# A change to a kernel

A Trainium2 kernel in raw Bass. Each change is traced through the code before it is run; then its result is given, and at the end why.

## The reference

~~~python
import numpy as np
import jax
import jax.numpy as jnp
def _softmax(x, axis=-1):
    return jax.nn.softmax(x, axis=axis)
def _gelu(x):
    return jax.nn.gelu(x, approximate=True)
def _silu(x):
    return jax.nn.silu(x)
def _sigmoid(x):
    return jax.nn.sigmoid(x)
def _layernorm(x, axis=-1, eps=1e-05):
    m = jnp.mean(x, axis=axis, keepdims=True)
    v = jnp.var(x, axis=axis, keepdims=True)
    return (x - m) / jnp.sqrt(v + eps)
def _scatter_add(tgt, idx, src, axis=0):
    return tgt.at[idx].add(src)
def _segment_sum(src, seg, n):
    return jax.ops.segment_sum(src, seg, n)
kernel_name = 'mk_adj_resnorm_d2_adj_r2_647af6'
def setup_inputs(seed: int=0):
    np.random.seed(seed)
    _w = jnp.asarray
    def _rec_inputs():
        import jax
        import jax.numpy as jnp
        _gk = jax.random.key(seed)
        x = -0.000929 + 1 * jax.random.normal(jax.random.fold_in(_gk, 1), (4096, 128), jnp.float32)
        _a = jax.random.bernoulli(jax.random.fold_in(_gk, 2), 0.00390625, (4096, 4096))
        adj = _a.astype(jnp.int32)
        return (x, adj)
    x, adj = _rec_inputs()
    def _L0_gnn_setup():
        import jax, jax.numpy as jnp
        import numpy as np
        from jax import lax
        N = 4096
        D = 128
        CHUNK = 128
        key = jax.random.key(seed)
        k1, k2 = jax.random.split(key)
        x = jax.random.normal(k1, (N, D), dtype=jnp.float32)
        adj = jax.random.randint(k2, (N, N), 0, 2, dtype=jnp.int32)
        return {'x': x, 'adj': adj}
    _L0_gnn_all = _L0_gnn_setup()
    _L0_gnn_in = {k: v for k, v in _L0_gnn_all.items() if k in ()}
    del _L0_gnn_all
    def _L1_gnn_setup():
        import jax, jax.numpy as jnp
        import numpy as np
        N = 4096
        IN = 128
        OUT = 128
        THR = 0.0001
        ALPHA = 0.2
        NEG = -1000000000.0
        key = jax.random.key(seed)
        k1, k2, k3, k4 = jax.random.split(key, 4)
        inp = jax.random.normal(k1, (N, IN), jnp.float32)
        W = jax.random.normal(k2, (IN, OUT), jnp.float32) * (1.414 * np.sqrt(2.0 / (IN + OUT)))
        a = jax.random.normal(k3, (2 * OUT, 1), jnp.float32) * (1.414 * np.sqrt(2.0 / (2 * OUT + 1)))
        adj = jax.random.randint(k4, (N, N), 0, 2, jnp.int32)
        return {'input': inp, 'W': W, 'a': a, 'adj': adj, 'M': N}
    _L1_gnn_all = _L1_gnn_setup()
    _L1_gnn_in = {k: v for k, v in _L1_gnn_all.items() if k in ('W', 'a')}
    del _L1_gnn_all
    return {'x': x, 'adj': adj, 'L1_gnn_W': _L1_gnn_in['W'], 'L1_gnn_a': _L1_gnn_in['a']}
def reference(x, adj, L1_gnn_W, L1_gnn_a):
    import jax
    import jax.numpy as jnp
    def _L0_gnn_ref(x, adj):
        import jax, jax.numpy as jnp
        import numpy as np
        from jax import lax
        N = 4096
        D = 128
        CHUNK = 128
        n, d = x.shape
        neg = jnp.finfo(x.dtype).min
        adj_chunks = adj.reshape(n // CHUNK, CHUNK, n)
        def step(carry, a):
            mask = a != 0
            masked = jnp.where(mask[:, :, None], x[None, :, :], neg)
            m = jnp.max(masked, axis=1)
            has_nbr = jnp.any(mask, axis=1)
            out = jnp.where(has_nbr[:, None], m, jnp.zeros((), x.dtype))
            return (carry, out)
        _, out = lax.scan(step, None, adj_chunks)
        return out.reshape(n, d)
    def _L1_gnn_ref(input, W, a, adj, M):
        import jax, jax.numpy as jnp
        import numpy as np
        N = 4096
        IN = 128
        OUT = 128
        THR = 0.0001
        ALPHA = 0.2
        NEG = -1000000000.0
        h = input @ W
        a_src = a[:OUT, 0]
        a_dst = a[OUT:, 0]
        e = jax.nn.leaky_relu((h[:M] @ a_src)[:, None] + (h @ a_dst)[None, :], negative_slope=ALPHA)
        valid = (adj[:M] > 0) & (h.sum(axis=1) != 0)[None, :]
        att = jax.nn.softmax(jnp.where(valid, e, NEG), axis=1)
        att = jnp.where(valid, att, 0.0)
        L = valid.sum(axis=1).astype(h.dtype)
        top = att.max(axis=1)
        attention = jnp.where(att >= THR, att, 0.0) * L[:, None]
        attention = jnp.where((top > THR)[:, None], attention, 0.0)
        h_prime = attention @ h
        return jax.nn.elu(h[:M] + h_prime)
    x = _layernorm(x + _L0_gnn_ref(x, adj), axis=-1)
    x = _layernorm(x + _L1_gnn_ref(x, L1_gnn_W, L1_gnn_a, adj, 4096), axis=-1)
    return x
_drawn_inputs = setup_inputs
def setup_inputs(seed=0):
    import zlib
    import numpy as np
    out = dict(_drawn_inputs(seed))
    spreads = {}
    factors = {}
    for name, (base, spread) in spreads.items():
        noise = np.random.default_rng([zlib.crc32(name.encode()), seed]).standard_normal(out[name].shape)
        drawn = base * np.exp(spread * noise) if base else spread * noise
        out[name] = jnp.asarray(drawn.astype(out[name].dtype))
    for name, factor in factors.items():
        out[name] = (out[name] * factor).astype(out[name].dtype)
    return out
~~~

## The kernel

This version passes the check below. Parts that the changes do not touch are left out, as marked.

~~~python
from contextlib import ExitStack
import concourse.bass as bass
import concourse.mybir as mybir
ALU = mybir.AluOpType
ACT = mybir.ActivationFunctionType
AX = mybir.AxisListType
F32, BF16, I32, U32 = mybir.dt.float32, mybir.dt.bfloat16, mybir.dt.int32, mybir.dt.uint32
P = 128
N = 4096
D = 128
TILES = N // P
GT = 4
GROUPS = TILES // GT
ROWS = GT * P
SEG = 128
SEGS = N // SEG
PAIRS = SEGS // 2
NONE = SEG - 1
QUARTERS = 4
QUARTER = SEGS // QUARTERS
QPAIRS = QUARTER // 2
PARTS = [(0, 6), (6, 12), (12, 17), (17, 22), (22, 27), (27, 32)]
PART = 6
NPARTS = len(PARTS)
BLOCK = 15
BLOCKS = 10
COUNT, REST, PICKS = BLOCKS, BLOCKS + 1, BLOCKS + 2
CODES = BLOCKS + 3
CODE_UNIT = 512.0
EXPONENT = 0x7F800000
TOPK = 16
LEVELS = 3
LIST = 24
DIRECT = 5
EXTRA = 10
SLOTS = DIRECT + EXTRA
ABSENT = -(2.0 ** 64)
HCOLS = D + 5
ZCOL, TCOL, DCOL, VCOL, SCOL = D, D + 1, D + 2, D + 3, D + 4
HPAD = HCOLS + 1
EPS, THR, ALPHA, NEG = 1e-5, 1e-4, 0.2, -1e9
MARGIN = 1.01
STEEP = 3.0
T_SHIFT = 40.0
D_RANGE, S_RANGE = 24.0, 24.0
CHUNK = 32
CHUNKS = N // CHUNK
DENSE_MAX_STEPS = 6
DENSE_ATTEND_STEPS = 20
CHUNK_STEPS = 2
LATE = [("x1_turn", 1, 3), ("heads", 4, 3), ("prefix", 8, 1), ("route", 9, 2), ("extra_idx", 11, 1),
        ("turned_place", 12, 1), ("acc_turn", 12, 2)]
SPAN = 3
# ... lines 54 to 63 left out
FILL = {use: i for i, use in enumerate(fills())}
FILLS = len(FILL)
class Steps:
    def __init__(self, eng, sem, per, turn):
        self.eng, self.sem, self.per, self.base, self.k = eng, sem, per, turn * per, 0
    def __call__(self, instruction, passed=None):
        self.k += 1
        instruction.then_inc(self.sem, 1)
        self.eng.wait_ge(self.sem, self.base + self.k)
        if passed is not None:
            self.eng.sem_inc(passed, 1)
    def end(self):
        assert self.k == self.per, (self.k, self.per)
class Tally:
    def __init__(self, eng, sem):
        self.eng, self.sem, self.n = eng, sem, 0
    def mark(self, instruction):
        self.n += 1
        instruction.then_inc(self.sem, 1)
        return self.n
    def after(self, n):
        self.eng.wait_ge(self.sem, n)
def build(nc, x, adj, W, a, out, x_tab, adjT, x1_all, h_all, d_all, v_all):
    with ExitStack() as ctx:
        def sb(name, shape, dt=F32):
            return ctx.enter_context(nc.sbuf_tensor(name, shape, dt))
        def ps(name, shape):
            return ctx.enter_context(nc.psum_tensor(name, shape, F32))
        def sem(name):
            return ctx.enter_context(nc.semaphore(name))
        ident = sb("ident", [P, P])
        ones = sb("ones", [P, P])
        before = sb("before", [P, P])
        first = sb("first", [P, P], BF16)
        place_iota = sb("place_iota", [P, P])
# ... lines 99 to 101 left out
        is_source = sb("is_source", [P, 1])
        two_ones = sb("two_ones", [P, P], BF16)
        code_row = sb("code_row", [P, SEGS, CODES], BF16)
        is_row = sb("is_row", [P, 2])
        block_id = sb("block_id", [P, BLOCKS])
        ident_bf = sb("ident_bf", [P, P], BF16)
        codebook = sb("codebook", [P, CODES], BF16)
        taken_book = sb("taken_book", [P, CODES], BF16)
        code_val = sb("code_val", [P, BLOCKS - 1])
        code_base = sb("code_base", [P, CODES])
        code_off = sb("code_off", [P, BLOCKS - 1])
        code_int = sb("code_int", [P, BLOCKS - 1], I32)
        code_in = sb("code_in", [P, BLOCKS - 1])
        seg16 = sb("seg16", [P, SEGS, BLOCKS])
        absent = sb("absent", [P, D])
        w_aug = sb("w_aug", [P, HCOLS])
        ws_rep = sb("ws_rep", [P, P])
        wT = sb("wT", [P, D])
        a3 = sb("a3", [P, 3])
        adj_in = sb("adj_in", [P, QUARTERS, GT, QUARTER * SEG], BF16)
        at = sb("at", [P, SEGS, ROWS], BF16)
        hot = sb("hot", [P, 4, ROWS], BF16)
        x_split = sb("x_split", [P, 3, SEGS, D], BF16)
        acc = sb("acc", [P, 2, ROWS])
        accm = sb("accm", [P, 2, ROWS])
        codes = sb("codes", [P, GT, SEGS, CODES])
        keys2 = sb("keys2", [P, 2, SEGS * BLOCKS])
        rest_count = sb("rest_count", [P, TILES])
        level = sb("level", [P, GT, LEVELS, TOPK])
        level_head = sb("level_head", [P, GT, LEVELS, TOPK], I32)
        expo = sb("expo", [P, GT, LEVELS, TOPK], I32)
        key_int = sb("key_int", [P, GT, TOPK], I32)
        low = sb("low", [P, GT, TOPK], I32)
        seg_of = sb("seg_of", [P, GT, TOPK], I32)
        code_at = sb("code_at", [P, GT, TOPK])
        wide = sb("wide", [P, GT, LEVELS * TOPK])
        wide2 = sb("wide2", [P, GT, LEVELS * TOPK])
# ... lines 139 to 141 left out
        idx = sb("idx", [P, GT, DIRECT], U32)
        idx_extra = sb("idx_extra", [P, EXTRA], U32)
# ... lines 144 to 147 left out
        C = sb("C", [P, GT, P])
        CT = sb("CT", [P, ROWS])
        G = sb("G", [P, 32, D])
# ... lines 151 to 236 left out
        psS = ps("psS", [P, 2, 1024])
# ... lines 238 to 241 left out
        turn_home = psA[:, :].bitcast(BF16).rearrange("p (s i) -> p s i", s=2)
        code_home = psC[:, 0:GT * QUARTER * CODES].rearrange("p (t s c) -> p t s c", t=GT, s=QUARTER)
        psN = [psT, psR]
        consts_pool = sem("consts_pool")
        consts_dve = sem("consts_dve")
        weights_loaded = sem("weights_loaded")
        wT_ready = sem("wT_ready")
        wT_copied = sem("wT_copied")
        wa_ready = sem("wa_ready")
        w_aug_ready = sem("w_aug_ready")
        x_blank = sem("x_blank")
        x_loaded = sem("x_loaded")
        tab_stored = sem("tab_stored")
        split_high = sem("split_high")
        split_rest = sem("split_rest")
        split_mid = sem("split_mid")
        split_rest2 = sem("split_rest2")
        split_low = sem("split_low")
        adj_loaded = [sem(f"adj_loaded{b}") for b in range(QUARTERS)]
        turned = sem("turned")
        at_ready = sem("at_ready")
        at_stored = [sem(f"at_stored{k}") for k in range(QUARTERS)]
        direct_read = sem("direct_read")
        ranked = sem("ranked")
        hot_ready = sem("hot_ready")
        filled = [sem(f"filled{b}") for b in range(2)]
        free = [sem(f"free{b}") for b in range(2)]
        coded = sem("coded")
        codes_copied = sem("codes_copied")
        codes_read = sem("codes_read")
        hot_used = sem("hot_used")
        dve_step = sem("dve_step")
        list_ready = sem("list_ready")
        extra_known = sem("extra_known")
        placed = sem("placed")
        gathered = sem("gathered")
        extra_gathered = sem("extra_gathered")
        extra_ready = sem("extra_ready")
# ... lines 280 to 383 left out
        def wait_fill(eng, use):
            i = FILL[use]
            eng.wait_ge(filled[i % 2], i // 2 + 1)
            return i % 2
        def wait_taken(eng, what, g):
            i = FILL[what, g, 0]
            eng.wait_ge(free[i % 2], i // 2 + 1)
        block = ctx.enter_context(nc.Block())
        @block.sync
        def _(sp):
            def store_quarter(g, k):
                sp.wait_ge(at_ready, g * PAIRS + (k + 1) * QPAIRS)
                sp.dma_start(adjT[g][:, k * QUARTER:(k + 1) * QUARTER, :], at[:, k * QUARTER:(k + 1) * QUARTER, :]
                             ).then_inc(at_stored[k], 16)
            def load_own(g):
                if g:
                    sp.wait_ge(own_used, g)
                sp.dma_start(own[:, :, :], x_g[g]).then_inc(own_loaded, 16)
            def store_x1(g):
                sp.wait_ge(x1_ready, g + 1)
                sp.dma_start(x1_g[g], x1w[:, :, :]).then_inc(x1_stored, 16)
            x_s = x.rearrange("(s p) d -> p s d", p=SEG)
            sp.dma_start(xs[0:96, :, :], x_s[0:96]).then_inc(x_loaded, 16)
            sp.wait_ge(x_blank, 1)
            sp.dma_start(xs[96:112, :, :], x_s[96:112]).then_inc(x_loaded, 16)
            sp.dma_start(xs[112:NONE, :, :], x_s[112:NONE]).then_inc(x_loaded, 16)
            sp.dma_start(w_aug[:, 0:D], W).then_inc(weights_loaded, 16)
            with nc.allow_non_contiguous_dma("two columns of 128"):
                sp.dma_start(a3[:, 0:1], a[D:2 * D, :]).then_inc(weights_loaded, 16)
                sp.dma_start(a3[:, 2:3], a[0:D, :]).then_inc(weights_loaded, 16)
            sp.dma_start(x_tab[1:N + 1, :], x).then_inc(tab_stored, 16)
            sp.wait_ge(consts_dve, 1)
            sp.dma_start(x_tab[0:1, :], absent[0:1, :]).then_inc(tab_stored, 16)
            load_own(0)
            for g in range(GROUPS + SPAN):
                for k in range(QUARTERS):
                    if g < GROUPS:
                        store_quarter(g, k)
                    if k == 0 and 0 <= g - 3 < GROUPS:
                        store_x1(g - 3)
                    if k == 3 and 0 < g - 1 < GROUPS:
                        load_own(g - 1)
            for k in range(QUARTERS):
                sp.wait_ge(at_stored[k], 16 * GROUPS)
            sp.wait_ge(x1_stored, 16 * GROUPS)
            def load_at(q):
                g, k = q // NPARTS, q % NPARTS
                if q >= 5:
                    sp.wait_ge(w_ready, q - 4)
                s0, s1 = PARTS[k]
                sp.dma_start(at_ring[q % 5][:, 0:s1 - s0, :], adjT[g][:, s0:s1, :]).then_inc(at_loaded[q % 5], 16)
            def load_x1(g):
                if g >= 2:
                    sp.wait_ge(x1_used, g - 1)
                sp.dma_start(x1in[:, g % 2, :, :], x1_g[g]).then_inc(x1_loaded[g % 2], 16)
            def store_out(g):
                sp.wait_ge(out_ready, g + 1)
                sp.dma_start(out_g[g], out4[:, g % 2, :, :]).then_inc(out_stored[g % 2], 16)
            sp.wait_ge(coded, GROUPS * QUARTERS)
            for q in range(5):
                load_at(q)
            sp.wait_ge(extra_ready, GROUPS)
            load_x1(0)
            load_x1(1)
# ... lines 448 to 454 left out
            def dense():
                with sp.Fori(0, TILES) as t:
# ... lines 457 to 470 left out
                    sp.sem_inc(sp_passed, 1)
                sp.dma_start(d_rows, d_all.rearrange("n c -> (n c)").partition_broadcast(P)).then_inc(d_rows_loaded, 16)
                sp.dma_start(v_rows, v_all.rearrange("n c -> (n c)").partition_broadcast(P)).then_inc(d_rows_loaded, 16)
                sp.dma_start(h_rows, h_all.rearrange("(t p) d -> p t d", p=P)).then_inc(d_rows_loaded, 16)
                with sp.Fori(0, TILES) as t:
                    sp.dma_start(d_adj, adj_t[t]).then_inc(e_tile_loaded, 16)
# ... lines 477 to 487 left out
        def _(pool):
            def load_adj(g, k):
                if g >= GROUPS:
                    return
                if g:
                    pool.wait_ge(turned, (g - 1) * PAIRS + (k + 1) * QPAIRS)
                pool.dma_start(adj_in[:, k, :, :], adj_g[g][:, :, k * QUARTER * SEG:(k + 1) * QUARTER * SEG]
                               ).then_inc(adj_loaded[k], 16)
            load_adj(0, 0)
            pool.iota(before[:, :], [[-1, P]], base=0, channel_multiplier=1,
                      allow_small_or_imprecise_dtypes=True).then_inc(consts_pool, 1)
            pool.iota(part_id[:, :], [[0, 1]], base=0, channel_multiplier=1,
                      allow_small_or_imprecise_dtypes=True).then_inc(consts_pool, 1)
            pool.iota(code_val[:, :], [[-BLOCK, BLOCKS - 1]], base=0, channel_multiplier=1,
                      allow_small_or_imprecise_dtypes=True).then_inc(consts_pool, 1)
            pool.iota(block_id[:, :], [[1, BLOCKS]], base=0, channel_multiplier=0,
                      allow_small_or_imprecise_dtypes=True).then_inc(consts_pool, 1)
            pool.iota(seg16[:, :, :], [[16, SEGS], [0, BLOCKS]], base=0, channel_multiplier=0,
                      allow_small_or_imprecise_dtypes=True).then_inc(consts_pool, 1)
            pool.iota(place_iota[:, :], [[1, P]], base=1 - P, channel_multiplier=0,
                      allow_small_or_imprecise_dtypes=True).then_inc(consts_pool, 1)
            pool.iota(row_id[:, :], [[P, TILES]], base=0, channel_multiplier=1,
                      allow_small_or_imprecise_dtypes=True).then_inc(consts_pool, 1)
            for k in range(1, QUARTERS):
                pool.wait_ge(adj_loaded[k - 1], 16)
                load_adj(0, k)
            def gather_direct(g, tiles):
                pool.wait_ge(list_ready, g + 1)
                if g:
                    pool.wait_ge(direct_read, g)
                else:
                    pool.wait_ge(tab_stored, 32)
                for t in tiles:
                    for k in range(DIRECT):
                        pool.indirect_dma_start(
                            out=G[:, k * GT + t, :], out_offset=None, in_=x_tab,
                            in_offset=bass.IndirectOffsetOnAxis(ap=idx[:, t, k:k + 1], axis=0),
                        ).then_inc(gathered, 16)
            def gather_extra(g, ks):
                wait_taken(pool, "extra_idx", g)
                if g:
                    pool.wait_ge(extra_ready, g)
                for k in ks:
                    pool.indirect_dma_start(
                        out=G[:, DIRECT * GT + k, :], out_offset=None, in_=x_tab,
                        in_offset=bass.IndirectOffsetOnAxis(ap=idx_extra[:, k:k + 1], axis=0),
                    ).then_inc(extra_gathered, 16)
            for g in range(GROUPS + 1):
                load_adj(g + 1, 0)
                if g:
                    gather_direct(g - 1, (0, 1))
                load_adj(g + 1, 1)
                if g:
                    gather_direct(g - 1, (2, 3))
                load_adj(g + 1, 2)
                if g:
                    gather_extra(g - 1, range(0, EXTRA // 2))
                load_adj(g + 1, 3)
                if g:
                    gather_extra(g - 1, range(EXTRA // 2, EXTRA))
            pool.wait_ge(ex_listed, 1)
            pool.wait_ge(w_used, GROUPS * NPARTS)
            pool.indirect_dma_start(
                out=ex_adj, out_offset=None, in_=adj,
                in_offset=bass.IndirectOffsetOnAxis(ap=exact_idx[:, 0:1], axis=0)).then_inc(ex_loaded, 16)
            pool.wait_ge(x1_stored, 16 * GROUPS)
            pool.indirect_dma_start(
                out=ex_x1, out_offset=None, in_=x1_all,
                in_offset=bass.IndirectOffsetOnAxis(ap=exact_idx[:, 0:1], axis=0)).then_inc(ex_rows, 16)
            pool.wait_ge(ex_out_ready, 1)
            pool.wait_ge(out_stored[0], 16 * (GROUPS // 2))
            pool.wait_ge(out_stored[1], 16 * (GROUPS // 2))
            pool.indirect_dma_start(
                out=out, out_offset=bass.IndirectOffsetOnAxis(ap=exact_idx[:, 0:1], axis=0),
                in_=ex_out, in_offset=None).then_inc(ex_stored, 16)
            pool.wait_ge(ex_stored, 16)
        @block.scalar
        def _(act):
# ... lines 566 to 570 left out
            def split(k, i):
                s0, s1 = k * QUARTER, (k + 1) * QUARTER
                if i == 1:
                    act.wait_ge(split_rest, k + 1)
                if i == 2:
                    act.wait_ge(split_rest2, k + 1)
                nc.scalar.copy(x_split[:, i, s0:s1, :], xs[:, s0:s1, :]).then_inc((split_high, split_mid, split_low)[i], 1)
# ... lines 578 to 581 left out
            act.wait_ge(consts_pool, 7)
            act.wait_ge(consts_dve, 6)
            def evict(p):
                if p >= GROUPS * PAIRS:
# ... lines 586 to 592 left out
            def heat(g, s):
                n = g * SEGS + s
                act.wait_ge(ranked, n + 1)
                if n >= 4:
                    act.wait_ge(hot_used, n - 3)
                nc.scalar.activation(hot[:, n % 4, :], psR[:, n % 2, :], ACT.Relu, bias=is_none[:, :]).then_inc(hot_ready, 1)
            def copy_codes(q):
                g, k = q // QUARTERS, q % QUARTERS
                act.wait_ge(coded, q + 1)
                if g and k == 0:
                    act.wait_ge(codes_read, g)
                nc.scalar.copy(codes[:, :, k * QUARTER:(k + 1) * QUARTER, :].rearrange("p t s c -> p t (s c)"),
                               psC[:, 0:GT * QUARTER * CODES].rearrange("p (t c) -> p t c", t=GT)).then_inc(codes_copied, 1)
            def turn_place(g):
                b = wait_fill(act, ("turned_place", g, 0))
                nc.scalar.copy(CT[:, :], psS[:, b, 0:ROWS]).then_inc(free[b], 1)
            def deviation(g):
                act.wait_ge(var_ready, g + 1)
                nc.scalar.sqrt(std[:, :], mv[:, :, 1]).then_inc(std_ready, 1)
            def turn_x1(g):
                b = wait_fill(act, ("x1_turn", g, 0))
                nc.scalar.copy(x1T[:, g * ROWS:(g + 1) * ROWS], psS[:, b, 0:ROWS]).then_inc(free[b], 1)
            def save_heads(g):
                b = wait_fill(act, ("heads", g, 0))
                for i in range(2):
                    save = nc.scalar.copy(h_seg[:, g * GT + 2 * i:g * GT + 2 * i + 2, 0:HCOLS],
                                          psS[:, b, i * 512:i * 512 + 2 * HPAD].rearrange("p (t c) -> p t c", c=HPAD)
                                          [:, :, 0:HCOLS])
                save.then_inc(free[b], 1)
            evict(0)
            evict(1)
# ... lines 624 to 650 left out
            def spread_rho(g):
                act.wait_ge(s_spread, g + 1)
                if g >= 2:
                    act.wait_ge(relu_ready, (g - 1) * SEGS)
                nc.scalar.activation(rho[:, g % 2, :], psS[:, 0, 0:ROWS], ACT.Exp, bias=cols[:, 3:4], scale=1.0 - ALPHA
                                     ).then_inc(rho_ready, 1)
# ... lines 657 to 672 left out
            def save_mine(g):
                act.wait_ge(own_h, g + 1)
                for b in range(2):
                    save = nc.scalar.copy(mine[:, 2 * b:2 * b + 2, 0:HCOLS],
                                          psH[b][:, 0:2 * HPAD].rearrange("p (t c) -> p t c", c=HPAD)[:, :, 0:HCOLS])
                save.then_inc(mine_ready, 1)
            def logs(g):
                act.wait_ge(zt_ready, g + 1)
                nc.scalar.activation(lnzt[:, :, :], zt[:, :, :], ACT.Ln, bias=zero1[:, :]).then_inc(lnzt_ready, 1)
            def uexp(g):
                act.wait_ge(neg_ready, g + 1)
                nc.scalar.activation(e4, e4, ACT.Exp, bias=zero1[:, :]).then_inc(uexp_ready, 1)
            def deviation1(g):
                act.wait_ge(var1_ready, g + 1)
                nc.scalar.sqrt(std[:, :], mv[:, :, 1]).then_inc(std1_ready, 1)
# ... lines 688 to 753 left out
        def _(pe):
# ... lines 755 to 769 left out
            def rank(n):
                if n >= GROUPS * SEGS:
                    return
                pe.wait_ge(at_ready, n // 2 + 1)
                if n >= 2:
                    pe.wait_ge(hot_ready, n - 1)
                nc.tensor.matmul(psR[:, n % 2, :], first[:, :], at[:, n % SEGS, :], start=True, stop=True
                                 ).then_inc(ranked, 1)
            def claim(use):
                i = FILL[use]
                if i >= 2:
                    pe.wait_ge(free[i % 2], i // 2)
                return i % 2
            def select(g, s):
# ... lines 784 to 822 left out
            def extra_idx(g):
                b = claim(("extra_idx", g, 0))
                pe.wait_ge(placed, g + 1)
                for t in range(GT):
                    mm = nc.tensor.matmul(psS[:, b, 0:EXTRA], C[:, t, :], listed[:, g % 2, t, DIRECT:SLOTS],
                                          start=(t == 0), stop=(t == GT - 1))
                mm.then_inc(filled[b], 1)
            def turned_place(g):
                b = claim(("turned_place", g, 0))
                for t in range(GT):
                    mm = nc.tensor.transpose(psS[:, b, t * P:(t + 1) * P], C[:, t, :], ident[:, :])
                mm.then_inc(filled[b], 1)
            def route(g):
                b = claim(("route", g, 0))
                pe.wait_ge(extra_ready, g + 1)
                wait_taken(pe, "turned_place", g)
                nc.tensor.matmul(psS[:, b, 0:ROWS], extra_max[:, :], CT[:, :], start=True, stop=True).then_inc(filled[b], 1)
            def acc_turn(g):
                b = claim(("acc_turn", g, 0))
                wait_taken(pe, "route", g)
                for t in range(GT):
                    mm = nc.tensor.transpose(psS[:, b, t * P:(t + 1) * P], accm[:, g % 2, t * P:(t + 1) * P], ident[:, :])
                mm.then_inc(filled[b], 1)
            def x1_turn(g):
                b = claim(("x1_turn", g, 0))
                pe.wait_ge(x1_ready, g + 1)
                for t in range(GT):
                    mm = nc.tensor.transpose(psS[:, b, t * P:(t + 1) * P], x1w[:, t, :], ident[:, :])
                mm.then_inc(filled[b], 1)
            def heads(g):
                b = claim(("heads", g, 0))
                wait_taken(pe, "x1_turn", g)
                for t in range(GT):
                    at_col = t // 2 * 512 + t % 2 * HPAD
                    mm = nc.tensor.matmul(psS[:, b, at_col:at_col + HCOLS], x1T[:, (g * GT + t) * P:(g * GT + t + 1) * P],
                                          w_aug[:, :], start=True, stop=True)
                mm.then_inc(filled[b], 1)
            pe.wait_ge(consts_dve, 8)
            pe.wait_ge(weights_loaded, 48)
            nc.tensor.transpose(psS[:, 0, 0:P], w_aug[:, 0:D], ident[:, :]).then_inc(wT_ready, 1)
# ... lines 863 to 898 left out
            for b in range(2):
                pe.wait_ge(free[b], (FILLS + 1 - b) // 2)
            nc.tensor.matmul(psS[:, 1, 0:3 * P], ones[:, :], spread3[:, :, :].rearrange("p k c -> p (k c)"),
                             start=True, stop=True).then_inc(lim_spread, 1)
            def spread_s(g):
                if g:
                    pe.wait_ge(rho_ready, g)
                else:
                    pe.wait_ge(w_aug_ready, 2)
                nc.tensor.matmul(psS[:, 0, 0:ROWS], ws_rep[:, :], x1T[:, g * ROWS:(g + 1) * ROWS], start=True, stop=True
                                 ).then_inc(s_spread, 1)
# ... lines 910 to 949 left out
            def list_suspects(g):
                pe.wait_ge(suspects_placed, g + 1)
                pe.wait_ge(suspects_taken, 2 * g + 1)
                for t in range(GT):
                    mm = nc.tensor.matmul(psS[:, 1, 8:9], C[:, t, :], row_id[:, g * GT + t:g * GT + t + 1],
                                          start=(t == 0), stop=(t == GT - 1))
                mm.then_inc(suspects_listed, 1)
# ... lines 957 to 982 left out
            def ex_turn(j):
                if j >= 2:
                    pe.wait_ge(ex_wT_ready, j - 1)
                nc.tensor.transpose(psT[:, j % 2, 0:P], ex_w[:, j * SEG:(j + 1) * SEG], ident[:, :]
                                    ).then_inc(ex_w_turned, 1)
            def ex_weigh(j):
                pe.wait_ge(ex_wT_ready, j + 1)
                lhs = ex_wT[:, j % 8 // 4, (j % 4) * P:(j % 4 + 1) * P]
                nc.tensor.matmul(psR[:, 0, 0:D], lhs, h_seg[:, j, 0:D], start=(j == 0), stop=(j == SEGS - 1)
                                 ).then_inc(ex_summed, 1)
# ... lines 993 to 1016 left out
                                              start=(c == 0), stop=(c == TILES - 1))
                    mm.then_inc(e_sum_ready, 1)
            pe.wait_ge(ex_stored, 16)
            pe.wait_ge(flag_ready, 1)
            with pe.If(pe.value_load(flag_int[0:1, 0:1], min_val=0, max_val=1) > 0):
                dense()
        @block.vector
        def _(dve):
            V = nc.vector
            own_t = Tally(dve, dve_step)
            mark, after = own_t.mark, own_t.after
            V.memset(xs[96:P, :, :], ABSENT).then_inc(x_blank, 1)
            V.memset(absent[:, :], ABSENT).then_inc(consts_dve, 1)
            V.memset(ones[:, :], 1.0).then_inc(consts_dve, 1)
            V.memset(a3[:, 1:2], 1.0).then_inc(consts_dve, 1)
            V.memset(two_ones[:, :], 1.0)
            V.memset(minus1[:, :], -1.0)
            V.memset(zero1[:, :], 0.0)
            V.memset(w_aug[:, D:D + 2], 0.0)
            V.memset(base[:, :], 0.0)
            V.memset(exact_row[:, :], 0.0)
            V.memset(suspect[:, :], 0.0)
            V.memset(has_extra[:, :], 0.0)
            V.memset(code_row[:, :, :], 0.0)
            V.memset(code_base[:, COUNT:PICKS], 1.0)
            V.memset(code_base[:, PICKS:CODES], 0.0)
            dve.wait_ge(consts_pool, 7)
            V.tensor_scalar(ident[:, :], before[:, :], 0.0, None, ALU.is_equal).then_inc(consts_dve, 1)
            V.tensor_scalar(is_none[:, :], part_id[:, :], float(NONE), None, ALU.is_equal)
            V.tensor_scalar(is_row[:, 0:1], part_id[:, :], 0.0, None, ALU.is_equal)
            V.tensor_scalar(is_row[:, 1:2], part_id[:, :], 1.0, None, ALU.is_equal)
            V.tensor_scalar(is_source[:, :], part_id[:, :], float(NONE), None, ALU.is_lt).then_inc(consts_dve, 1)
            dve.wait_ge(consts_dve, 5)
            V.tensor_scalar(before[:, :], before[:, :], 0.0, None, ALU.is_lt).then_inc(consts_dve, 1)
            dve.wait_ge(consts_dve, 6)
            V.tensor_copy(ident_bf[:, :], ident[:, :])
            V.tensor_tensor(first[:, 0:NONE], ident[:, 0:NONE], before[:, 0:NONE], ALU.subtract)
            V.tensor_scalar(first[:, NONE:P], before[:, NONE:P], -1.0, None, ALU.mult).then_inc(consts_dve, 1)
            m = mark(V.tensor_scalar(code_off[:, :], code_val[:, :], 0.0, float(BLOCK - 1), ALU.max, ALU.min))
            m5 = mark(V.tensor_scalar(block_id[:, :], block_id[:, :], float(BLOCKS - 2), None, ALU.min))
# ... lines 1057 to 1077 left out
            V.tensor_scalar(taken_book[:, 0:PICKS], code_base[:, 0:PICKS], is_source[:, :], -1.0, ALU.mult, ALU.mult
                            ).then_inc(consts_dve, 1)
            def split_off(k, i):
                s0, s1 = k * QUARTER, (k + 1) * QUARTER
                dve.wait_ge((split_high, split_mid)[i], k + 1)
                V.tensor_tensor(xs[:, s0:s1, :], xs[:, s0:s1, :], x_split[:, i, s0:s1, :], ALU.subtract
                                ).then_inc((split_rest, split_rest2)[i], 1)
# ... lines 1085 to 1091 left out
            def best(g, u):
                b = wait_fill(dve, ("select", g, u))
                if u == 0:
                    if g:
                        after(merge_mark[0])
                    V.tensor_copy(acc_flat, psS[:, b, :]).then_inc(free[b], 1)
                else:
                    dve.wait_ge(free[last_max[0][0]], last_max[0][1])
                    V.tensor_tensor(acc_flat, acc_flat, psS[:, b, :], ALU.max).then_inc(free[b], 1)
                last_max[0] = (b, FILL["select", g, u] // 2 + 1)
            def join(g):
                dve.wait_ge(free[last_max[0][0]], last_max[0][1])
                if g >= 2:
                    i = FILL["acc_turn", g - 2, 0]
                    dve.wait_ge(filled[i % 2], i // 2 + 1)
                merge_mark[0] = mark(V.tensor_tensor(accm[:, g % 2, :], acc[:, 0, :], acc[:, 1, :], ALU.max))
            top_mark = {}
            def count(g):
                dve.wait_ge(codes_copied, (g + 1) * QUARTERS)
                tiles = slice(g * GT, (g + 1) * GT)
                V.tensor_reduce(deg[:, tiles], codes[:, :, :, COUNT], AX.X, ALU.add)
                V.tensor_reduce(rest_count[:, tiles], codes[:, :, :, REST], AX.X, ALU.add)
                V.tensor_reduce(pick_count[:, tiles], codes[:, :, :, PICKS], AX.X, ALU.add)
# ... lines 1115 to 1125 left out
            def decode(g):
                after(top_mark[GT - 1])
                bits = level_head[:, :, :, :]
                def top_bit(l):
                    return mark(V.tensor_scalar(bits[:, :, l, :], level[:, :, l, :].bitcast(I32), EXPONENT, None,
                                                ALU.bitwise_and))
                def less_bit(l):
                    return mark(V.tensor_tensor(level[:, :, l + 1, :], level[:, :, l, :], bits[:, :, l, :].bitcast(F32),
                                                ALU.subtract))
                bit0 = top_bit(0)
                as_int = mark(V.tensor_copy(key_int[:, :, :], level[:, :, 0, :]))
                after(bit0)
                rest1 = less_bit(0)
                after(as_int)
                seg = mark(V.tensor_scalar(seg_of[:, :, :], key_int[:, :, :], 4, 31, ALU.logical_shift_right, ALU.bitwise_and))
                after(rest1)
                bit1 = top_bit(1)
                lows = mark(V.tensor_scalar(low[:, :, :], key_int[:, :, :], 511, None, ALU.bitwise_and))
                after(bit1)
                rest2 = less_bit(1)
                after(seg)
                seg_part = mark(V.tensor_scalar(code_at[:, :, :], seg_of[:, :, :], float(SEG - 16 * BLOCK), 151.0, ALU.mult,
                                                ALU.add))
                after(rest2)
                bit2 = top_bit(2)
                after(seg_part)
                starts = mark(V.scalar_tensor_tensor(out=code_at[:, :, :], in0=low[:, :, :], scalar=float(BLOCK),
                                                     in1=code_at[:, :, :], op0=ALU.mult, op1=ALU.add))
                after(bit2)
                exps = mark(V.tensor_scalar(expo[:, :, :, :], bits, 23, None, ALU.logical_shift_right))
                after(exps)
                sources = mark(V.tensor_tensor(wide[:, :, :].rearrange("p t (l c) -> p t l c", l=LEVELS),
                                               code_at[:, :, :].unsqueeze(2).to_broadcast([P, GT, LEVELS, TOPK]),
                                               expo[:, :, :, :], ALU.subtract))
                after(sources)
                wide_mark[0] = mark(V.scalar_tensor_tensor(
                    out=wide[:, :, :], in0=level[:, :, :, :].rearrange("p t l c -> p t (l c)"), scalar=CODE_UNIT,
                    in1=wide[:, :, :], op0=ALU.is_ge, op1=ALU.mult))
            list_mark = [0]
            def make_lists(g, half):
                lst = listed[:, g % 2, :, :]
                after(list_mark[0] if half else wide_mark[0])
                for r in (range(1, 3) if half else range(1)):
                    src, dst = (wide, wide2) if r % 2 == 0 else (wide2, wide)
                    for t in range(GT):
                        a = mark(V.max(lst[:, t, 8 * r:8 * r + 8], src[:, t, :]))
                    after(a)
                    if r < 2:
                        for t in range(GT):
                            a = mark(V.match_replace(dst[:, t, :], lst[:, t, 8 * r:8 * r + 8], src[:, t, :], 0.0))
                        after(a)
                        list_mark[0] = a
                if not half:
                    return
                if g:
                    dve.wait_ge(gathered, 16 * GT * DIRECT * g)
                V.tensor_scalar(idx[:, :, :], lst[:, :, 0:DIRECT], 0.0, float(N), ALU.max, ALU.min).then_inc(list_ready, 1)
                V.tensor_scalar(has_extra[:, 1:GT + 1], lst[:, :, DIRECT], 0.0, None, ALU.is_gt).then_inc(extra_known, 1)
                a = mark(V.tensor_scalar(junk[:, :, :], lst, 0.0, 0.0, ALU.is_gt, ALU.add,
                                         accum_out=list_sums[:, g, 0:1]))
                after(a)
                mark(V.tensor_scalar(junk[:, :, SLOTS:LIST], lst[:, :, SLOTS:LIST], 0.0, 0.0, ALU.is_gt, ALU.add,
                                     accum_out=list_sums[:, g, 1:2]))
            def place_extras(g):
                b = wait_fill(dve, ("prefix", g, 0))
                V.scalar_tensor_tensor(out=place[:, :], in0=psS[:, b, 0:GT], scalar=float(1 - P), in1=has_extra[:, 1:GT + 1],
                                       op0=ALU.add, op1=ALU.mult).then_inc(free[b], 1)
                wait_taken(dve, "prefix", g)
                if g:
                    i = FILL["turned_place", g - 1, 0]
                    dve.wait_ge(filled[i % 2], i // 2 + 1)
                V.tensor_tensor(C[:, :, :], place_iota[:, :].unsqueeze(1).to_broadcast([P, GT, P]),
                                place[:, :].unsqueeze(2).to_broadcast([P, GT, P]), ALU.is_equal).then_inc(placed, 1)
                mark(V.scalar_tensor_tensor(out=over[:, :], in0=place[:, :], scalar=0.0, in1=has_extra[:, 1:GT + 1],
                                            op0=ALU.is_ge, op1=ALU.mult, accum_out=over_sums[:, g:g + 1]))
            def list_extras(g):
                b = wait_fill(dve, ("extra_idx", g, 0))
                if g:
                    dve.wait_ge(extra_gathered, 16 * EXTRA * g)
                V.tensor_scalar(idx_extra[:, :], psS[:, b, 0:EXTRA], 0.0, float(N), ALU.max, ALU.min).then_inc(free[b], 1)
            def direct_max(g):
                dve.wait_ge(gathered, 16 * GT * DIRECT * (g + 1))
                G2 = G[:, 0:2 * GT, :]
                a = mark(V.tensor_tensor(G2, G2, G[:, 2 * GT:4 * GT, :], ALU.max))
                after(a)
                a = mark(V.tensor_tensor(G[:, 0:GT, :], G[:, 0:GT, :], G[:, GT:2 * GT, :], ALU.max))
                after(a)
                if g:
                    wait_taken(dve, "acc_turn", g - 1)
                V.tensor_tensor(gmax[:, :, :], G[:, 0:GT, :], G[:, 4 * GT:5 * GT, :], ALU.max).then_inc(direct_read, 1)
            def extra_rows(g):
                dve.wait_ge(extra_gathered, 16 * EXTRA * (g + 1))
                at0 = DIRECT * GT
                half = EXTRA // 2
                a = mark(V.tensor_tensor(G[:, at0:at0 + half, :], G[:, at0:at0 + half, :], G[:, at0 + half:at0 + 2 * half, :],
                                         ALU.max))
                after(a)
                a = mark(V.tensor_tensor(G[:, at0:at0 + 2, :], G[:, at0:at0 + 2, :], G[:, at0 + 2:at0 + 4, :], ALU.max))
                after(a)
                a = mark(V.tensor_tensor(G[:, at0, :], G[:, at0, :], G[:, at0 + 1, :], ALU.max))
                after(a)
                V.tensor_tensor(extra_max[:, :], G[:, at0, :], G[:, at0 + 4, :], ALU.max).then_inc(extra_ready, 1)
            def take_route(g):
                b = wait_fill(dve, ("route", g, 0))
                V.tensor_tensor(accm[:, g % 2, :], accm[:, g % 2, :], psS[:, b, 0:ROWS], ALU.max).then_inc(free[b], 1)
            def aggregate(g):
                b = wait_fill(dve, ("acc_turn", g, 0))
                dve.wait_ge(own_loaded, 16 * (g + 1))
                dve.wait_ge(direct_read, g + 1)
                V.tensor_tensor(y[:, :, :], psS[:, b, 0:ROWS].rearrange("p (t d) -> p t d", d=D), gmax[:, :, :], ALU.max
                                ).then_inc(free[b], 1)
                wait_taken(dve, "acc_turn", g)
                V.tensor_tensor(y[:, :, :], y[:, :, :], own[:, :, :], ALU.add).then_inc(own_used, 1)
# ... lines 1239 to 1289 left out
            for b in range(2):
                dve.wait_ge(free[b], (FILLS + 1 - b) // 2)
            V.tensor_reduce(ext3[:, 0:1], h_seg[:, :, DCOL], AX.X, ALU.max)
            V.tensor_reduce(ext3[:, 1:2], h_seg[:, :, DCOL], AX.X, ALU.min)
# ... lines 1294 to 1323 left out
            def num(g, b):
                return psN[g % 2][:, b, 0:2 * HPAD].rearrange("p (t c) -> p t c", c=HPAD)
            def take_sums(g):
# ... lines 1327 to 1342 left out
                dve.wait_ge(u_ready, g + 1)
                V.tensor_scalar(e4, u4, 0.0, None, ALU.min).then_inc(neg_ready, 1)
                V.tensor_scalar(p4, u4, 0.0, None, ALU.max).then_inc(dve_step, 1)
                own_t.n += 1
                return own_t.n
# ... lines 1348 to 1400 left out
            def take_list(g):
                dve.wait_ge(suspects_listed, g + 1)
                V.tensor_tensor(exact_row[:, 0:1], exact_row[:, 0:1], psS[:, 1, 8:9], ALU.add).then_inc(suspects_taken, 1)
# ... lines 1404 to 1446 left out
            dve.wait_ge(ex_u_ready, 1)
            V.tensor_scalar(e4[:, 0, :], u4[:, 0, :], 0.0, None, ALU.min).then_inc(ex_neg_ready, 1)
            a = ex.mark(V.tensor_scalar(p4[:, 0, :], u4[:, 0, :], 0.0, None, ALU.max))
            dve.wait_ge(ex_uexp_ready, 1)
# ... lines 1451 to 1464 left out
            V.tensor_scalar(ex_out, y4[:, 0, :], mv[:, 0, 0:1], rstd[:, 0:1], ALU.subtract, ALU.mult
                            ).then_inc(ex_out_ready, 1)
            def check(i, *args, **kw):
                return mark(V.tensor_scalar(chk[:, i:i + 1], *args, **kw))
            V.tensor_reduce(chk[:, 2:3], pick_count[:, :], AX.X, ALU.add)
# ... lines 1470 to 1496 left out
            def dense_max(t):
# ... lines 1498 to 1521 left out
                step(V.reciprocal(d_rstd, d_std))
                V.tensor_scalar(d_x1, d_y0, d_mv[:, 0:1], d_rstd, ALU.subtract, ALU.mult).then_inc(d_x1_ready, 1)
                step.end()
            def dense_attend(t):
# ... lines 1526 to 1545 left out
                step(V.tensor_tensor(d_u, d_hsum, h_own, ALU.add))
                V.tensor_scalar(d_uneg, d_u, 0.0, None, ALU.min).then_inc(e_neg_ready, 1)
                step(V.tensor_scalar(d_upos, d_u, 0.0, None, ALU.max))
                dve.wait_ge(e_uexp_ready, t + 1)
# ... lines 1550 to 1555 left out
                step(V.reciprocal(d_rstd, d_std))
                V.tensor_scalar(d_x1, d_y0, d_mv[:, 0:1], d_rstd, ALU.subtract, ALU.mult).then_inc(e_y_ready, 1)
                step.end()
            def dense():
                dve.sem_inc(d_chunk_used, 2)
                with dve.Fori(0, TILES) as t:
                    dense_max(t)
                dve.wait_ge(d_rows_loaded, 48)
                with dve.Fori(0, TILES) as t:
                    dense_attend(t)
# ... lines 1566 to 1569 left out
_INS = ['x', 'adj', 'L1_gnn_W', 'L1_gnn_a']
def kernel(**inputs):
    import numpy as _np
    import concourse.bacc as _bacc
    from concourse import mybir as _mybir
    from concourse.bass_utils import run_bass_kernel_spmd as _run
    nc = _bacc.Bacc("TRN2", target_bir_lowering=False, num_devices=1)
    arrays, args = {}, []
    for name in _INS:
        a = _np.ascontiguousarray(inputs[name])
        arrays[f"in_{name}_dram"] = a
        args.append(nc.dram_tensor(f"in_{name}_dram", a.shape, _mybir.dt.from_np(a.dtype), kind="ExternalInput").ap())
    args.append(nc.dram_tensor("out_0_dram", (N, D), _mybir.dt.float32, kind="ExternalOutput").ap())
    args.append(nc.dram_tensor("x_tab_dram", (N + 1, D), _mybir.dt.float32, kind="Internal").ap())
    args.append(nc.dram_tensor("adjT_dram", (GROUPS, P, SEGS, ROWS), _mybir.dt.bfloat16, kind="Internal").ap())
    for name, cols in ("x1_dram", D), ("h_dram", D), ("d_dram", 1), ("v_dram", 1):
        args.append(nc.dram_tensor(name, (N, cols), _mybir.dt.float32, kind="Internal").ap())
    build(nc, *args)
    r = _run(nc, [arrays], core_ids=[0])
    return r.results[0]["out_0_dram"]
~~~

## The check

Each version is built for the chip and then run in the instruction-level simulator with its race detector on. The run must end, and the outputs must be finite and agree with the reference within bounds. A version can fail by a data race, a semaphore race, a deadlock, NaN or inf, wrong values, a read of memory that it has not written, or a refusal by the build. The simulator fills memory that was never written with NaN and refuses most reads of bytes that still belong to an earlier tile.

## Change 1, to the kernel above

~~~diff
--- before.py
+++ after.py
@@ -522,7 +522,7 @@
                         pool.indirect_dma_start(
                             out=G[:, k * GT + t, :], out_offset=None, in_=x_tab,
                             in_offset=bass.IndirectOffsetOnAxis(ap=idx[:, t, k:k + 1], axis=0),
-                        ).then_inc(gathered, 16)
+                            bounds_check=N - 1, oob_is_err=False).then_inc(gathered, 16)
             def gather_extra(g, ks):
                 wait_taken(pool, "extra_idx", g)
                 if g:
@@ -531,7 +531,7 @@
                     pool.indirect_dma_start(
                         out=G[:, DIRECT * GT + k, :], out_offset=None, in_=x_tab,
                         in_offset=bass.IndirectOffsetOnAxis(ap=idx_extra[:, k:k + 1], axis=0),
-                    ).then_inc(extra_gathered, 16)
+                        bounds_check=N - 1, oob_is_err=False).then_inc(extra_gathered, 16)
             for g in range(GROUPS + 1):
                 load_adj(g + 1, 0)
                 if g:
~~~

### Trace

1. Hunk 1, `gather_direct`: each of the 20 indirect DMAs per group (4 tiles x `DIRECT` 5) gains `bounds_check=N - 1, oob_is_err=False`, that is 4095. It touches `G[:, k * GT + t, :]`, `x_tab`, `idx` and the increment of `gathered`.
   Hunk 2, `gather_extra`: the same arguments on 10 DMAs per group; it touches `G[:, DIRECT * GT + k, :]`, `idx_extra` and `extra_gathered`.

2. Semaphore counts. Each DMA still carries `then_inc(..., 16)`. Group 0 gives 20 x 16 = 320, and `direct_max(0)` waits for `16 * GT * DIRECT * 1` = 320; group 3 waits for 1280, group 7 for 2560. The extras give 160 per group against `16 * EXTRA * (g + 1)`: 160, 640, 1280. The Trainium skill's DMA page says all 16 engines of a software-generated DMA post their increment whatever the transfer shape. It does not say what a dropped row does to the count, and nothing in the code points to a lost increment. No hang is found here.

3. Table size against the bound. `kernel` makes `x_tab_dram` as `(N + 1, D)`: 4097 rows, indices 0 to 4096. `sp.dma_start(x_tab[1:N + 1, :], x)` puts node j at row j + 1; row 0 is `absent`. The clamps are `0.0, float(N), ALU.max, ALU.min`, so 4096 is a legal index. A bound of 4095 leaves out exactly row 4096, the row of node 4095. With `oob_is_err=False` that row raises no error and is not fetched.

4. Can the list hold 4096? In `decode`, `code_at` = seg*(128 - 240) + 151 + low*15, with low = 16*seg + block, less the biased exponent 127 + e. The sum is 128*seg + 15*block + 24 - e. With `CODE_UNIT` = 2^9, e runs from 9, so the offset runs from 15 downwards. Node 4095 is segment 31, place 127, block 8, offset 8: 3968 + 120 + 8 = 4096. First node: 0 + 0 + 1 = 1. Middle, node 2048: 2048 + 0 + 1 = 2049. The code is node + 1, and 4096 is produced for node 4095.

5. Might the matrix path supply node 4095, making the gather redundant? `V.memset(xs[96:P, :, :], ABSENT)` fills partitions 96 to 127, and the last load is `xs[112:NONE, :, :]`, partitions 112 to 126. Partition 127 stays `ABSENT` in every segment, so `x_split` does not hold x[4095]. `is_source` is likewise true only below `NONE`. The lists are the only route for it. `select` and `code` are partly left out, but this rests on the printed loads.

6. How often does it happen? Adjacency density is 0.0039 over 4096 rows, so about 16 rows have node 4095 as a neighbour, about 2 per group of 512. In each, `V.max` gives the largest values first, and 4096 is the largest code, so it stands in slot k = 0: `G[:, t, :]`.

7. What does `G[:, t, :]` hold when the row is skipped? For g >= 1, `direct_max(g - 1)` left it in place through `V.tensor_tensor(G[:, 0:GT, :], G[:, 0:GT, :], G[:, GT:2 * GT, :], ALU.max)`: the max of slots 0 to 3 of another target, same partition. That is finite data of foreign neighbours. It enters `gmax`, then `y` in `aggregate`. Columns where it exceeds the true maximum come out too high, and columns where x[4095] was the maximum come out too low.

8. Group 0 has no earlier gather. Is G then unwritten, hence NaN? `G` is `[P, 32, D]` while 20 + 10 = 30 slots are used; `xs` has the same 32 x 128 shape and its declaration is among the left-out lines. If it is a view of G, group 0 finds finite split remainders; if not, NaN. The printed lines do not settle it.

9. Hunk 2: because the codes descend, 4096 sits in slot 0 and cannot reach slots `DIRECT` onward. Indices there stay below 4096, so this hunk drops nothing.

10. Does the fallback mend it? Of the flag's inputs, `pick_count`, `list_sums` and `over_sums` are counts, and none of these three sees fetched rows. The list still counts the entry, so these do not trip `dense`.

11. Weighing: certain by steps 3 to 7 is wrong, finite maxima in rows adjacent to node 4095, spread further through the second layer's neighbours. NaN in group 0 is the rival, depending on an unseen declaration. The 32-slot shape favours finite contents. The forecast is wrong values.

Verdict before the run: it gives wrong values (chance of passing: 5 in 100).

### Result

The version produced NaN or inf.

~~~text
NonfiniteError: G has 512 nan elements, 0.390625%
~~~

## Trying a fix

Steps 3 and 8 already hold the fault: 512 NaN are four 128-column rows, and 0.390625% makes the operand 131072 elements, the eight slots of `G2`. Row 4096 was skipped in unwritten slots. Both bounds must admit index `N`, the table's last row.

~~~diff
--- before.py
+++ after.py
@@ -523,5 +523,5 @@
                             out=G[:, k * GT + t, :], out_offset=None, in_=x_tab,
                             in_offset=bass.IndirectOffsetOnAxis(ap=idx[:, t, k:k + 1], axis=0),
-                            bounds_check=N - 1, oob_is_err=False).then_inc(gathered, 16)
+                            bounds_check=N, oob_is_err=False).then_inc(gathered, 16)
             def gather_extra(g, ks):
                 wait_taken(pool, "extra_idx", g)
@@ -532,5 +532,5 @@
                         out=G[:, DIRECT * GT + k, :], out_offset=None, in_=x_tab,
                         in_offset=bass.IndirectOffsetOnAxis(ap=idx_extra[:, k:k + 1], axis=0),
-                        bounds_check=N - 1, oob_is_err=False).then_inc(extra_gathered, 16)
+                        bounds_check=N, oob_is_err=False).then_inc(extra_gathered, 16)
             for g in range(GROUPS + 1):
                 load_adj(g + 1, 0)
~~~

The clamps keep every index in 0 to 4096, and `x_tab` has 4097 rows, so a bound of `N` drops nothing and every gathered slot is written before `direct_max` or `extra_rows` reads it. Counts, waits and space stay unchanged. The remaining risk is an exclusive reading of the bound, which would still drop row 4096; the four missing rows fit step 3's inclusive reading, without proving it. A pass is expected. Chance of passing: 94 in 100.

The patched version passed the check.

The run confirms that admitting row 4096 removes the NaN; the patched version was not run on a chip. The patch cures the fault and adds no wait. With the indices clamped to 4096, an inclusive bound of `N` drops nothing. The pass bears out the inclusive reading in the simulator, since an exclusive bound of `N` would still drop row 4096. "Both bounds must admit index `N`" is too strong: by step 9 the extras never carry 4096, so that hunk only keeps the bounds matched, and no run tested it alone.

## Why change 1 failed

A bound on a gather has to admit the largest index that carries data. Here the clamp and the shifted table set it: nodes sit one row up, so the last node needs the table's last row. Before the change no bound was passed, and that row was fetched. By the printed lines a chip would be harmed too: x[4095] is lost and whatever lies in SBUF enters the maximum (not run).

The trace in hindsight. Steps 3 to 7 reached the cause; step 11 picked the wrong symptom. It said "The 32-slot shape favours finite contents", after step 8 had supposed that `G` might share bytes with `xs` because the shapes match. The declaration of `xs` is left out, so step 8 was right that the printed lines do not settle it, but a shared shape does not show a view. No printed line writes `G` before `gather_direct(0, ...)`, and, since the simulator fills unwritten memory with NaN, the message points to skipped slots that held no earlier data.

With step 6's average of about two hits per group, a skipped row in group 0 is likely, and group 0 runs before the stale finite rows of step 7 can exist. Ranking by what is met first gives NaN, unless left-out lines write those bytes earlier. Step 11 instead ranked the later effect first and called it certain.

The arithmetic of steps 2 and 4 recounts correctly. The patched version has neither symptom from this cause, since row 4096 is now fetched.

To carry over. When a gather gains a bound that drops rows silently, compute the largest index that carries real data, and ask what the destination holds on the first trip. Where lines are left out, an allocation with no printed earlier writer may be unwritten, and a guess that it shares bytes with another tensor should not decide the forecast.
